# A change to a kernel

A Trainium2 kernel in raw Bass. Each change is traced through the code before it is run; then its result is given, and at the end why.

## The inputs

From the reference program:

~~~python
kernel_name = 'mk_adaln_ffn_d1_seqx_r4_7f282e'
_drawn_inputs = setup_inputs
def setup_inputs(seed: int=0):
    np.random.seed(seed)
    _w = jnp.asarray
    def _rec_inputs():
        import jax
        import jax.numpy as jnp
        _rk = jax.random.key(seed)
        x = -7.109e-05 + 0.9999 * jax.random.normal(jax.random.fold_in(_rk, 1), (32, 64, 1024), jnp.float32)
        _lenS = 64 - jax.random.randint(jax.random.fold_in(_rk, 7), (32,), 0, max(1, 64 // 4) + 1, jnp.int32)
        _lenS2 = 64 - jax.random.randint(jax.random.fold_in(_rk, 8), (32,), 0, max(1, 64 // 4) + 1, jnp.int32)
        itok_B_0_15 = jax.random.randint(jax.random.fold_in(_rk, 11), (32,), 0, 16, jnp.int32)
        return (x, itok_B_0_15)
    x, itok_B_0_15 = _rec_inputs()
    def _L0_cond_setup():
        import jax, jax.numpy as jnp
        import numpy as np
        B, C, T = (64, 64, 1024)
        S, D = (16, 64)
        key = jax.random.key(seed)
        k1, k2, k3 = jax.random.split(key, 3)
        x = jax.random.normal(k1, (B, C, T), dtype=jnp.float32)
        condition = jax.random.randint(k2, (B,), 0, S, dtype=jnp.int64)
        bound = float(np.sqrt(6.0 / C))
        weights = jax.random.uniform(k3, (S, C, D), dtype=jnp.float32, minval=-bound, maxval=bound)
        return {'x': x, 'condition': condition, 'weights': weights}
    _L0_cond_all = _L0_cond_setup()
    _L0_cond_in = {k: v for k, v in _L0_cond_all.items() if k in ('weights',)}
    del _L0_cond_all
    def _L0_ffn_setup():
        import jax, jax.numpy as jnp
        import numpy as np
        B, S, D, F = (4, 512, 1024, 4096)
        key = jax.random.key(seed)
        k = jax.random.split(key, 5)
        scale_in = 1.0 / np.sqrt(D)
        scale_out = 1.0 / np.sqrt(F)
        return {'input': jax.random.normal(k[0], (B, S, D), dtype=jnp.float32), 'inter_w': jax.random.normal(k[1], (D, F), dtype=jnp.float32) * scale_in, 'inter_b': jax.random.normal(k[2], (F,), dtype=jnp.float32) * 0.02, 'output_w': jax.random.normal(k[3], (F, D), dtype=jnp.float32) * scale_out, 'output_b': jax.random.normal(k[4], (D,), dtype=jnp.float32) * 0.02}
    _L0_ffn_all = _L0_ffn_setup()
    _L0_ffn_in = {k: v for k, v in _L0_ffn_all.items() if k in ('inter_w', 'inter_b', 'output_w', 'output_b')}
    del _L0_ffn_all
    return {'x': x, 'itok_B_0_15': itok_B_0_15, 'L0_cond_weights': _L0_cond_in['weights'], 'L0_ffn_inter_w': _L0_ffn_in['inter_w'], 'L0_ffn_inter_b': _L0_ffn_in['inter_b'], 'L0_ffn_output_w': _L0_ffn_in['output_w'], 'L0_ffn_output_b': _L0_ffn_in['output_b']}
def setup_inputs(seed=0):
    import zlib
    import numpy as np
    out = dict(_drawn_inputs(seed))
    spreads = {}
    factors = {'L0_ffn_inter_b': 5.585, 'L0_ffn_output_b': 3.976}
    for name, (base, spread) in spreads.items():
        noise = np.random.default_rng([zlib.crc32(name.encode()), seed]).standard_normal(out[name].shape)
        drawn = base * np.exp(spread * noise) if base else spread * noise
        out[name] = jnp.asarray(drawn.astype(out[name].dtype))
    for name, factor in factors.items():
        out[name] = (out[name] * factor).astype(out[name].dtype)
    return out
~~~

## The kernel

This version passes the check below. Parts that the changes do not touch are left out, as marked.

~~~python
from contextlib import ExitStack
import concourse.bass as bass
from concourse import mybir
F32 = mybir.dt.float32
F32R = mybir.dt.float32r
I32 = mybir.dt.int32
ALU = mybir.AluOpType
ACT = mybir.ActivationFunctionType
P = 128
BANK = 512
KIB = 1024
BASE = 1152
PRODUCTS = 7
FRESH = (0, 1, 5)
ROLE = (0, 1, 0, 1, 0, 1, 0)
RANK = 26
TARGETS = ((("10", 1),), (("01", 1),), (("30", -1),), (("00", 1), ("30", 1)), (("00", -1),),
           (("31", 1),), (("30", 1), ("31", 1)), (("21", -1),), (("01", -1),), (("31", -1),),
           (("20", -1), ("30", -1), ("31", -1)), (("30", -1),), (("10", 1), ("31", 1)), (), (("00", -1),), (("20", -1),),
           (("00", 1), ("01", 1), ("10", -1), ("11", -1)), (("01", -1), ("11", 1)), (("10", 1), ("11", 1)), (("21", 1),),
           (("20", 1),), (("00", -1), ("30", -1)), (("11", -1), ("21", 1)), (("11", -1), ("21", 1)), (("10", -1),),
           (("21", -1),))
FRESH2 = (0, 1, 6, 7, 8, 10, 17, 18, 19, 20, 21, 25)
P_PART = (0, 1, 15, 16, 4, None, 3, None, 5, None, 6, 7, None, None, 8, 6, 9, 10, 11, 12, None, 2, 13, 12, 14, 13)
Q_PART = (None, None, None, None, None, 0, None, 1, None, 2, 3, 4, 3, 5, None, 6, None, 3, 7, 8, 7, None, 7, None, None, 9)
P_PARTS, Q_PARTS = 17, 10
SUM_0 = (15, 16, 4)
SUM_2 = (3,)
BUFFER = (0, 1, 0, 0, 3, 0, 2, 0, 1, 2, 0, 6, 5, 2, 1, 4, 3, 0, 2, 5, 0, 3, 0, 2, 1, 0)
MIX = {2: 0, 3: 1, 6: 2, 5: 3, 7: 4, 9: 5, 10: 6, 11: 7, 13: 8, 17: 9, 14: 10, 18: 11, 20: 12, 21: 13, 22: 14, 23: 15, 24: 16, 25: 17}
B2_LATER = {"10": 12, "01": 8}
def adds(t):
    return 2 * sum(len(TARGETS[u]) for u in range(t + 1))
def build(nc, x, itok, cond_w, w1, b1, w2, b2, out):
    B, C, D = x.shape
    SETS = cond_w.shape[0]
    F = w1.shape[1]
    PER = P // C
    PASSES = 2
    TILES = B // PER // PASSES
    KB = D // P
    KH = KB // 2
    GROUP = 512
    NG = F // GROUP
    GROUPS = PASSES * NG
    CHUNKS = 2 * PRODUCTS
    S1STEPS = GROUPS * CHUNKS
    KS = NG
    RING = 3
    WARM = 11
    HRING = 5
    PAIRS = RANK * KS // 2
    TB = 4
    NPART = 10
    assert (PER, TILES, KB, NG, PASSES) == (2, 8, 8, 8, 2)
    x_tok = x.rearrange("(h j s) c t -> h (s c) j t", h=PASSES, s=PER)
    out_tok = out.rearrange("(h j s) c t -> h (s c) j t", h=PASSES, s=PER)
    cond_sets = cond_w.rearrange("s c d -> c s d")
    w1_v = w1.rearrange("(k p) f -> p k f", p=P)
    w2_v = w2.rearrange("(g r p) d -> r p g d", r=4, p=P)
    p_mem = nc.dram_tensor("p_mem", [P_PARTS, NG // 2, P, 2, BANK], F32, kind="Internal").ap()
    q_mem = nc.dram_tensor("q_mem", [Q_PARTS, NG // 2, P, 2, BANK], F32, kind="Internal").ap()
    y_raw_mem = nc.dram_tensor("y_raw_mem", [KH, P, 4, BANK], F32, kind="Internal").ap()
    y_mem = nc.dram_tensor("y_mem", [PRODUCTS, P, 2, KH, BANK], F32, kind="Internal").ap()
    with ExitStack() as ctx:
        def at(name, kib, shape, dt=F32):
            return nc.alloc_sbuf_tensor_at(name, [P, *shape], dt, offset=BASE + int(kib * KIB))
        def sem(name):
            return ctx.enter_context(nc.semaphore(name))
        w2_buf = [at(f"w2_buf{i}", k, [KS, BANK]) for i, k in enumerate((0, 16, 32, 48, 96, 128, 200))]
        OUT = {b: at(f"out{b}", k, [TB, BANK]) for b, k in
               (("10", 64), ("01", 72), ("30", 80), ("00", 88), ("31", 144), ("21", 152), ("20", 184), ("11", 192))}
        y = [at(f"y{i}", 16 * i, [2, KH, BANK], F32R) for i in range(PRODUCTS)]
        y_whole = {i: at(f"y_whole{i}", 16 * i + 8, [KH, BANK]) for i in (2, 3, 4, 5, 6)}
        b11 = t1_y = y_whole[2]
        b22 = y_whole[3]
# ... lines 77 to 79 left out
        w1_raw = [at("w1_raw0", 128, [KB, GROUP]), at("w1_raw1", 112, [KB, GROUP])]
        c11, c12, c22, c21 = (at(n, 144 + 4 * i, [2, BANK]) for i, n in enumerate(("c11", "c12", "c22", "c21")))
        g11, g12, g22, g21 = (at(n, 184 + 4 * i, [2, BANK]) for i, n in enumerate(("g11", "g12", "g22", "g21")))
        x1 = [at(f"x1_{j}", k, [D]) for j, k in enumerate((112, 116, 120, 124, 156, 216, 200, 184))]
        lhs = [at(f"lhs{i}", 160 + 4 * i, [2, BANK], F32R) for i in range(RING)]
        rhs = [at(f"rhs{i}", 172 + 4 * i, [2, BANK], F32R) for i in range(RING)]
        s4_w, s1_w, s2_w = (at(n, 172 + 4 * i, [KH, 2 * P]) for i, n in enumerate(("s4_w", "s1_w", "s2_w")))
        x0 = at("x0", 172, [TILES, D])
        y1_stage = [at(f"y1_stage{i}", 188 + 4 * i, [KB, P]) for i in range(2)]
        h_raw = [at(f"h_raw{i}", k, [2, BANK]) for i, k in enumerate((112, 116, 120, 124, 216))]
        part = [at(f"part{i}", 200 + 2 * i, [BANK]) for i in range(NPART)]
        part_second = {8: at("part8_second", 156, [BANK]), 9: at("part9_second", 158, [BANK])}
        y1_in = at("y1_in", 184, [4, BANK])
        y1_out = [at(f"y1_out{i}", 192 + 4 * i, [2, BANK], F32R) for i in range(2)]
        cond_all = at("cond_all", 204, [SETS, C])[0:C]
        wdiag = at("wdiag", 208, [PASSES * TILES, P])
# ... lines 96 to 100 left out
        ps = ctx.enter_context(nc.psum_tensor("ps", [P, 8, BANK], F32))
# ... lines 102 to 106 left out
        x1_in = [sem(f"x1_in{j}") for j in range(TILES)]
        x_in = {b: sem(f"x_in{b}") for b in OUT}
        b2_in = {b: sem(f"b2_in{b}") for b in OUT}
        w1_in = [[sem(f"w1_in{i}{k}") for k in range(2)] for i in range(2)]
        w2_in = [sem(f"w2_in{i}") for i in range(6)]
# ... lines 112 to 121 left out
        summed_0, summed_2 = sem("summed_0"), sem("summed_2")
        out_done, out_ended = sem("out_done"), sem("out_ended")
        ones_made = sem("ones_made")
        wdiag_zero = sem("wdiag_zero")
# ... lines 126 to 131 left out
        tile_done = sem("tile_done")
# ... lines 133 to 151 left out
        mixed = sem("mixed")
        acc_added = sem("acc_added")
        y1_t = sem("y1_t")
        y1_split = sem("y1_split")
        block = ctx.enter_context(nc.Block())
        def by_runs(columns):
            return columns.rearrange("p (b a) -> p a b", a=2)
        def runs(kept):
            return kept.rearrange("p (a b) -> p a b", a=2)
        def by_pairs(kept):
            return kept.rearrange("p (a b) -> p b a", a=2)
        def blk(b):
            return slice(b * P, (b + 1) * P)
        def step1(n, c):
            return n * CHUNKS + c
        def step2(t, q=0):
            return S1STEPS + t * KS + q
        def rhs_n(t, q=0):
            return t * KS + q
        def columns_of(n):
            return n if n < NG else 2 * NG - 1 - n
        def raw_of(n):
            return columns_of(n) % 2
        def w1_loads(n, k):
            if n <= NG:
                return min(n, NG - 1) // 2 + 1
            return NG // 2 + (n - NG + 1) // 2 - (k if n % 2 else 0)
        def sums_up_to(n):
            return n + 1 if n < NG else n
        def bank1(n, role, p):
            return 4 * (n % 2) + 2 * role + p
        def bank2(t, tb):
            return 4 * (t % 2) + tb
        def w1_part(n, c):
            i, p = divmod(c, 2)
            raw = w1_raw[raw_of(n)]
            lo, hi = slice(p * P, (p + 1) * P), slice((2 + p) * P, (3 + p) * P)
            return (raw[:, 0:KH, lo], s1_w[:, :, lo], s2_w[:, :, lo], s4_w[:, :, lo],
                    raw[:, 0:KH, hi], raw[:, KH:KB, lo], raw[:, KH:KB, hi])[i]
        def split1(s, part):
            return lhs[s % RING][:, part, :].rearrange("p (k f) -> p k f", k=KH)
        def w2_part(t, q):
            return w2_buf[BUFFER[t]][:, q, :]
        def h_part(t, q):
            return h_raw[(t * KS + q) // 2 % HRING][:, q % 2, :]
        def summed(n):
            return P_PART[2 * n // KS] is not None and Q_PART[2 * n // KS] is not None
        def sums(n):
            return sum(summed(i) for i in range(n % HRING, n + 1, HRING))
        def sum_tiles(n):
            return (c11, c12) if n % 2 == 0 else (c12, c11)
        def blocks(n):
            return (*sum_tiles(n), c22, c21) if n < NG - 1 else (g11, g12, g22, g21)
        def part_of(k, n):
            return part_second[k] if n >= NG and k in part_second else part[k]
        def kept(k, n):
            first, second = {4: (32, 16), 7: (16, 0), 8: (32, 0)}.get(k, (16, 16))
            return first * min(n, NG) + second * max(n - NG, 0)
        def wait_kept(engine, k, n):
            if n > NG and k == 8:
                engine.wait_ge(summed_0, 16 * len(SUM_0) * (n - NG))
            elif n > NG and k == 7:
                engine.wait_ge(summed_2, 16 * len(SUM_2) * (n - NG))
            elif n > 0:
                engine.wait_ge(part_kept[k], kept(k, n))
        def y1_item(n, c):
            slot = 6 * (n - 1) + c // 2 - 1
            kb, i = divmod(slot, PRODUCTS + 2)
            return kb * PRODUCTS + i - 2 if 0 < n < NG - 1 and c in range(2, CHUNKS, 2) and i >= 2 else None
        ALL_ACT, ALL_DVE = 10, 6
        BEHIND = (1, 1, 3, 3, 5, 5, 7, 9)
        def which(engine, i):
            return engine.value_load(itok_sb[0:1, i:i + 1], min_val=0, max_val=SETS - 1)
        def pick(i, number):
            j, s = divmod(i, PER)
            rows = slice(s * C, (s + 1) * C)
            return wdiag[rows, j:j + 1, rows], cond_all[:, bass.ds(number, 1), :]
        def out_of(dram, b):
            i, n = int(b[0]), int(b[1])
            return dram[i // 2, :, TB * (i % 2):TB * (i % 2 + 1), n * BANK:(n + 1) * BANK]
        ENDS = (slice(0, BANK // 2), slice(BANK // 2, BANK))
        LAST = RANK - 1
        ADDED = adds(LAST - 1)
        @block.sync
        def _(sp):
            def load_w1(n):
                i, g = raw_of(n), columns_of(n)
                if n == NG + 1:
                    sp.wait_ge(lhs_lo, step1(NG - 2, CHUNKS))
                    cols = slice(2 * P, GROUP)
                    sp.dma_start(w1_raw[i][:, 0:KH, cols],
                                 w1_v[:, 0:KH, g * GROUP + cols.start:g * GROUP + cols.stop]).then_inc(w1_in[i][0], 16)
                    return
                if n >= 2:
                    sp.wait_ge(lhs_lo, step1(n - 2, CHUNKS))
                for k in range(2):
                    cols = slice(0, GROUP)
                    if n == 0 and k == 0:
                        sp.dma_start(w1_raw[0][:, 0:KH, 0:2 * P], w1_v[:, 0:KH, 0:2 * P]).then_inc(a11_in, 16)
                        cols = slice(2 * P, GROUP)
                    sp.dma_start(w1_raw[i][:, k * KH:(k + 1) * KH, cols],
                                 w1_v[:, k * KH:(k + 1) * KH, g * GROUP + cols.start:g * GROUP + cols.stop]).then_inc(w1_in[i][k], 16)
            def keep(mem, i, n, tile, done):
                g = columns_of(n)
                sp.dma_start(mem[i, g // 2, :, g % 2, :], tile).then_inc(done, 16)
            def keep_part(mem, i, n, k):
                sp.wait_ge(part_made[k], n + 1)
                keep(mem, i, n, part_of(k, n)[:], part_kept[k])
            def keep_first(n, c):
                h11, h12, h22, h21 = blocks(n)
                if c == 0:
                    sp.wait_ge(c12_gelu, 2 * n + 2)
                    keep(p_mem, 13, n, h12[:, 1, :], c12_kept)
                    sp.wait_ge(c22_gelu, 2 * n + 2)
                    keep(p_mem, 14, n, h22[:, 1, :], c22_kept)
                if c == 1:
# ... lines 268 to 307 left out
            def keep_y1(item):
                kb, i = divmod(item, PRODUCTS)
                sp.wait_ge(y1_split, item + 1)
                sp.dma_start(y_mem[i][:, :, kb, :], y1_out[item % 2][:].bitcast(F32)).then_inc(y1_kept[item % 2], 16)
                if i == PRODUCTS - 1 and kb + 1 < KH:
                    sp.dma_start(y1_in[:], y_raw_mem[kb + 1]).then_inc(y1_back, 16)
            def load_y(i):
                if i == 0:
                    for k in range(2):
                        sp.wait_ge(y1_kept[k], 16 * KH * PRODUCTS // 2)
                sp.wait_ge(step_done, step1(NG - 1, 2 * i + 2))
                sp.dma_start(y[i][:].bitcast(F32), y_mem[i]).then_inc(y_in[i], 16)
            def load_h(n):
                t, u = divmod(n, KS // 2)
                if n >= HRING:
                    sp.wait_ge(lhs_lo, step2(0, 2 * (n - HRING) + 2))
                mem, i = (p_mem, P_PART[t]) if P_PART[t] is not None else (q_mem, Q_PART[t])
                sp.dma_start(h_raw[n % HRING][:], mem[i, u]).then_inc(h_in[n % HRING], 16)
            def load_w2(z, b):
                r, n = int(b[0]), int(b[1])
                sp.dma_start(w2_buf[z][:], w2_v[r][:, :, n * BANK:(n + 1) * BANK]).then_inc(w2_in[z], 16)
            def load_x(b):
                sp.dma_start(OUT[b][:], out_of(x_tok, b)).then_inc(x_in[b], 16)
            def store(b):
                sp.dma_start(out_of(out_tok, b), OUT[b][:]).then_inc(out_done, 16)
            sp.dma_start(cond_all[:, 0:SETS // 2], cond_sets[:, 0:SETS // 2]).then_inc(cond_in, 16)
            for j in range(2):
                sp.dma_start(x0[:, j, 0:BANK], x_tok[0, :, j, 0:BANK]).then_inc(x0_half[j], 16)
                sp.dma_start(x0[:, j, BANK:D], x_tok[0, :, j, BANK:D]).then_inc(x0_in[j], 16)
            for j in range(2, TILES):
                sp.dma_start(x0[:, j, :], x_tok[0, :, j, :]).then_inc(x0_in[j], 16)
# ... lines 339 to 343 left out
            for j in range(TILES):
                sp.wait_ge(y1_taken, 2 * (j + 1))
                n, cols = j // TB, blk(j % TB)
                for k in range(2):
                    sp.dma_start(y_raw_mem[:, :, 2 * k + n, cols].rearrange("k p t -> p k t"),
                                 y1_stage[j % 2][:, k * KH:(k + 1) * KH, :]).then_inc(y1_staged[j % 2], 16)
                if j == TB:
                    load_w1(1)
            for n in range(GROUPS):
                for c in range(CHUNKS):
# ... lines 354 to 364 left out
                    if (n, c) == (1, 2):
                        for i in range(2):
                            sp.wait_ge(y1_staged[i], 32 * TB)
                        sp.dma_start(y1_in[:], y_raw_mem[0]).then_inc(y1_back, 16)
                    if y1_item(n, c) is not None:
# ... lines 370 to 389 left out
            for n in range(HRING, PAIRS):
# ... lines 391 to 443 left out
                if n == 52:
                    load_x("11")
                if n == 60:
                    sp.wait_ge(acc_added, adds(12))
                    store("31")
                if n == 73:
                    sp.wait_ge(rhs_lo, rhs_n(16, KS))
                    sp.wait_ge(mixed, 4 * (MIX[18] + 1))
                    load_w2(3, "11")
                if n == 77:
                    sp.wait_ge(rhs_lo, rhs_n(17, KS))
                    load_w2(0, "10")
                if n == 80:
                    sp.wait_ge(acc_added, adds(17))
                    store("01")
                if n == 86:
                    sp.wait_ge(mixed, 4 * (MIX[20] + 1))
                    load_w2(4, "30")
                if n == 91:
                    sp.wait_ge(acc_added, adds(20))
                    store("20")
                if n == 96:
                    sp.wait_ge(acc_added, adds(21))
                    store("00")
                    store("30")
                load_h(n)
            sp.wait_ge(acc_added, adds(23))
            store("11")
            sp.wait_ge(acc_added, adds(24))
            store("10")
            for tb in range(TB):
                sp.wait_ge(acc_added, ADDED + 2 + tb)
                cols = slice(0, BANK) if tb < TB - 1 else ENDS[0]
                sp.dma_start(out_of(out_tok, "21")[:, tb, cols], OUT["21"][:, tb, cols]).then_inc(out_done, 16)
            sp.wait_ge(out_done, 16 * (7 + TB))
            sp.wait_ge(out_ended, 16)
        @block.gpsimd
        def _(pool):
            nc.gpsimd.memset(wdiag[0:C, :, C:P], 0.0).then_inc(wdiag_zero, 1)
            nc.gpsimd.memset(wdiag[C:P, :, 0:C], 0.0).then_inc(wdiag_zero, 1)
            pool.wait_ge(itok_in, 16)
            number = which(pool, 0)
            pool.wait_ge(cond_in, 32)
            for i in range(0, TILES * PER, 3):
                to, of = pick(i, which(pool, i) if i > 0 else number)
                nc.gpsimd.tensor_copy(to, of).then_inc(picked[0], 1)
            pool.wait_ge(picked[0], 6)
            def picks1(first_j, end_j):
                for i in range((TILES + first_j) * PER, (TILES + end_j) * PER):
                    to, of = pick(i, which(pool, i))
                    nc.gpsimd.tensor_copy(to, of).then_inc(picked1, 1)
                pool.wait_ge(picked1, end_j * PER)
            def sum_part(i, n, k, done):
                g = columns_of(n)
                pool.dma_start(p_mem[i, g // 2, :, g % 2, :], part_of(k, n)[:], accum_op=ALU.add).then_inc(done, 16)
            def sum_0(n):
                if n == NG:
                    for k in (4, 6, 8):
                        wait_kept(pool, k, NG)
                pool.wait_ge(part_made[8], n + 1)
                for i in SUM_0:
                    sum_part(i, n, 8, summed_0)
            def sum_2(n):
                pool.wait_ge(part_made[7], n + 1)
                for i in SUM_2:
                    sum_part(i, n, 7, summed_2)
            picks1(0, TILES)
            for n in range(NG, GROUPS):
                sum_0(n)
                sum_2(n)
            def add_b2(b):
                cols = slice(int(b[1]) * BANK, (int(b[1]) + 1) * BANK)
                if b in B2_LATER:
                    pool.wait_ge(acc_added, adds({"10": 0, "01": 1}[b]))
                else:
                    pool.wait_ge(x_in[b], 16)
                for tb in range(TB):
                    pool.dma_start(OUT[b][:, tb, :], b2[cols].partition_broadcast(P), accum_op=ALU.add).then_inc(b2_in[b], 16)
            def add_second(n):
                t, u = divmod(n, KS // 2)
                pool.wait_ge(h_in[n % HRING], 16 * (n // HRING + 1))
                pool.dma_start(h_raw[n % HRING][:], q_mem[Q_PART[t], u], accum_op=ALU.add).then_inc(h_sum[n % HRING], 16)
            for b in ("30", "00", "31", "01", "21", "20", "10"):
                add_b2(b)
            for k in range(NPART):
                wait_kept(pool, k, GROUPS)
            pool.wait_ge(g11_kept, 16 * NG)
            for n in range(PAIRS):
                if n == 60:
                    add_b2("11")
                if summed(n):
                    add_second(n)
        @block.tensor
        def _(pe):
            def cond(n):
                for j in range(n * TB, (n + 1) * TB):
                    pe.wait_ge(x0_half[j] if j < 2 else x0_in[j], 16)
                    for e in range(3):
                        pe.wait_ge(picked[e], len(range(e, PER * (j + 1), 3)))
                    for kb in range(KB):
                        if j < 2 and kb == KH:
                            pe.wait_ge(x0_in[j], 16)
                        if j == TB:
                            pe.wait_ge(kept_dve if kb % 2 else kept_act, kb // 2 + 1)
                        last = nc.tensor.matmul(ps[:, kb, blk(j - n * TB)], x0[:, j, blk(kb)], wdiag[:, j, :],
                                                start=True, stop=True)
                        if j == n * TB + TB - 1:
                            last.then_inc(cond_done, 1)
            def cond1(j):
# ... lines 553 to 559 left out
                for kb in range(KB):
                    last = nc.tensor.matmul(ps[:, 4 + 2 * (j % 2) + kb // KH, blk(kb % KH)], x1[j][:, blk(kb)],
                                            wdiag[:, TILES + j, :], start=True, stop=True)
                    if kb % KH == KH - 1:
                        last.then_inc(cond1_done, 1)
            def first(n, c):
                i, p = divmod(c, 2)
                s = step1(n, c)
                bank = bank1(n, ROLE[i], p)
                if i == 0 and n >= 2:
                    pe.wait_ge(c21_gelu, 2 * (n - 2) + p + 1)
# ... lines 571 to 589 left out
                    pe.wait_ge(y_in[i], 16)
                pe.wait_ge(lhs_lo, s + 1)
                hi, lo = split1(s, 0), split1(s, 1)
                for k in range(KH):
                    if (n, p) == (0, 0) and k % 2 == 0:
                        pe.wait_ge(y_split, 2 * i + k // 2 + 1)
                    for u, (w, part) in enumerate(((hi, 0), (hi, 1), (lo, 0))):
                        last = nc.tensor.matmul(ps[:, bank, :], w[:, k, :], by_pairs(y[i][:, part, k, :]),
                                                start=(i in FRESH and k == 0 and u == 0),
                                                stop=(k == KH - 1 and u == 2), skip_group_check=True)
                last.then_inc(step_done, 1)
            def second(t, q):
                s, r = step2(t, q), rhs_n(t, q) % RING
                pe.wait_ge(lhs_lo, s + 1)
                pe.wait_ge(rhs_lo, rhs_n(t, q) + 1)
                for tb in range(TB):
                    if q == 0 and t >= 2 and tb % 2 == 0:
                        pe.wait_ge(acc_added, adds(t - 3) + (tb // 2 + 1) * len(TARGETS[t - 2]))
                    if q == 0 and t < 2 and tb == 0:
                        pe.wait_ge(c21_gelu, 2 * (GROUPS - 1 + t))
                        pe.wait_ge(c11_added, 2 * (GROUPS - 1 + t))
                    for u, (a, w) in enumerate(((0, 0), (0, 1), (1, 0))):
                        last = nc.tensor.matmul(ps[:, bank2(t, tb), :], lhs[s % RING][:, a, blk(tb)], by_pairs(rhs[r][:, w, :]),
                                                start=(t in FRESH2 and q == 0 and u == 0),
                                                stop=(q == KS - 1 and u == 2), skip_group_check=True)
                last.then_inc(step_done, 1)
            def last_two():
                t, q = LAST, KS - 2
                s, r = step2(t, q), rhs_n(t, q)
                pe.wait_ge(lhs_lo, s + 2)
                pe.wait_ge(rhs_lo, r + 2)
                for tb in range(TB):
                    if tb == TB - 1:
                        pe.wait_ge(acc_added, ADDED + 1)
                    for e, cols in enumerate(ENDS if tb == TB - 1 else (slice(0, BANK),)):
                        bank = bank2(t - e, tb)
                        for i in range(2):
                            for u, (a, w) in enumerate(((0, 0), (0, 1), (1, 0))):
                                last = nc.tensor.matmul(ps[:, bank, cols], lhs[(s + i) % RING][:, a, blk(tb)],
                                                        by_pairs(rhs[(r + i) % RING][:, w, :])[:, cols.start // 2:cols.stop // 2, :],
                                                        start=(e == 1 and i == 0 and u == 0),
                                                        stop=(i == 1 and u == 2), skip_group_check=True)
                        last.then_inc(tile_done, 1)
            pe.wait_ge(ones_made, 1)
            for i in range(WARM):
                nc.tensor.matmul(ps[:, i % 2, 0:P], ones[:, 0:P], ones[:, P:2 * P], start=True, stop=True)
            pe.wait_ge(wdiag_zero, 2)
            for n in range(2):
                cond(n)
            for n in range(GROUPS):
                for c in range(CHUNKS):
                    first(n, c)
                    if n == 0:
                        for j in range(TILES):
                            if BEHIND[j] == c:
                                cond1(j)
            for t in range(RANK):
                for q in range(KS if t < LAST else KS - 2):
                    second(t, q)
            last_two()
        @block.scalar
        def _(act):
            def y_keep(n):
                for kb in ((0, 2, 4, 6), (0, 2, 4, 5, 6, 7))[n]:
                    act.wait_ge(cond_done, n * KB + kb + 1)
                    to = ((b11, b12), (b21, b22))[kb // KH][n]
                    nc.scalar.activation(runs(to[:, kb % KH, :]), by_runs(ps[:, kb, :]), ACT.Copy).then_inc(kept_act, 1)
            def y1_take(j):
                for k in range(2):
                    act.wait_ge(cond1_done, 2 * j + k + 1)
                    if j >= 2 and k == 0:
                        act.wait_ge(y1_staged[j % 2], 32 * (j // 2))
                    nc.scalar.activation(y1_stage[j % 2][:, k * KH:(k + 1) * KH, :].rearrange("p k t -> p (k t)"),
                                         ps[:, 4 + 2 * (j % 2) + k, :], ACT.Copy).then_inc(y1_taken, 1)
            def y_high(i):
                for u in range(2):
                    if i in (0, 3, 5):
                        act.wait_ge(kept_act, {0: u + 1, 3: ALL_ACT, 5: ALL_ACT}[i])
                        act.wait_ge(kept_dve, {0: u + 1, 3: ALL_DVE, 5: ALL_DVE}[i])
                    else:
                        act.wait_ge(y_t, 2 * (0, 1, 2, 0, 3, 0, 4)[i] + u - 1)
                    whole = (b11, t1_y, t2_y, b22, t3_y, b21, t4_y)[i]
                    half = slice(2 * u, 2 * u + 2)
                    nc.scalar.activation(y[i][:, 0, half, :], whole[:, half, :], ACT.Copy).then_inc(y_hi, 1)
            def high1(n, c):
                i, p = divmod(c, 2)
                s = step1(n, c)
                if s >= RING:
                    act.wait_ge(step_done, s - RING + 1)
                if i == 0 and n == 0:
                    act.wait_ge(a11_in, 16)
                elif i in (0, 5, 6):
                    act.wait_ge(w1_in[raw_of(n)][i != 0], 16 * w1_loads(n, int(i != 0)))
                else:
                    act.wait_ge(s_made[(None, 0, 1, 3, 2)[i]], sums_up_to(n))
                nc.scalar.activation(split1(s, 0), w1_part(n, c), ACT.Copy).then_inc(lhs_hi, 1)
            def copy1(n, c, p, to, copied):
                act.wait_ge(step_done, step1(n, c) + 1)
                nc.scalar.activation(to[:, p, :], ps[:, bank1(n, ROLE[c // 2], p), :], ACT.Copy).then_inc(copied, 1)
            def gelu(n, m, p, to, of, made):
                col = 4 * columns_of(n) + 2 * m + p
                nc.scalar.activation(to[:, p, :], of, ACT.Gelu_apprx_tanh, bias=b1_col[:, col:col + 1]).then_inc(made, 1)
            def gelu_c11(n, p):
                act.wait_ge(c11_added, 2 * n + p + 1)
                if n >= NG:
                    act.wait_ge(part_made[7], n)
                    act.wait_ge(c11_kept, 32 * NG)
                if n > NG:
                    act.wait_ge(g11_kept, 16 * (n - NG))
                gelu(n, 0, p, blocks(n)[0], sum_tiles(n)[0][:, p, :], c11_gelu)
            def gelu_c21(n, p):
                act.wait_ge(step_done, step1(n, 12 + p) + 1)
                if 0 < n and p == 0:
                    act.wait_ge(part_made[7], n)
                    act.wait_ge(c21_kept, 16 * min(n, NG))
                gelu(n, 1, p, blocks(n)[3], ps[:, bank1(n, 0, p), :], c21_gelu)
            def negate(n, k, of, of_made):
                act.wait_ge(of_made, 2 * n + 2 if k == 8 or n >= NG else 2 * n + 1)
                wait_kept(act, k, n)
                if n == NG:
                    act.wait_ge(c21_kept, 16 * NG)
                nc.scalar.activation(part_of(k, n)[:], of, ACT.Copy, scale=-1.0).then_inc(part_made[k], 1)
            def trail(n, c):
                if c == 0:
                    gelu_c11(n, 0)
                    if n >= NG:
                        negate(n, 9, g22[:, 0, :], c22_gelu)
                if c == 1:
                    gelu_c11(n, 1)
                    gelu_c21(n, 0)
                    if n < NG:
                        negate(n, 8, blocks(n)[0][:, 1, :], c11_gelu)
                if c == 2:
                    gelu_c21(n, 1)
                    if n < NG:
                        negate(n, 9, blocks(n)[3][:, 0, :], c21_gelu)
# ... lines 726 to 766 left out
            def high2(t, q):
                s, r, n = step2(t, q), rhs_n(t, q) % RING, rhs_n(t, q) // 2
                act.wait_ge(step_done, s - RING + 1)
                act.wait_ge(h_in[n % HRING], 16 * (n // HRING + 1))
                if summed(n):
                    act.wait_ge(h_sum[n % HRING], 16 * sums(n))
                nc.scalar.activation(lhs[s % RING][:, 0, :], h_part(t, q), ACT.Copy).then_inc(lhs_hi, 1)
                if t in MIX:
                    act.wait_ge(mixed, 4 * MIX[t] + q // 2 + 1)
                elif q == 0:
                    act.wait_ge(w2_in[BUFFER[t]], {0: 16, 1: 16, 4: 16, 8: 32, 12: 16, 15: 32, 16: 32, 19: 16}[t])
                nc.scalar.activation(runs(rhs[r][:, 0, :]), by_runs(w2_part(t, q)), ACT.Copy).then_inc(rhs_hi, 1)
            def y1_high(kb, i):
                item = kb * PRODUCTS + i
                if i == 0:
                    act.wait_ge(y1_back, 16 * (kb + 1))
                if i in (1, 2, 4, 6):
                    act.wait_ge(y1_t, 4 * kb + {1: 1, 2: 2, 4: 3, 6: 4}[i])
                if item >= 2:
                    act.wait_ge(y1_kept[item % 2], 16 * (item // 2))
                nc.scalar.activation(runs(y1_out[item % 2][:, 0, :]), by_runs(y1_in[:, (0, 0, 0, 3, 1, 2, 2)[i], :]), ACT.Copy).then_inc(y1_hi, 1)
# ... lines 788 to 792 left out
            act.wait_ge(itok_in, 16)
            number = which(act, 1)
            act.wait_ge(cond_in, 32)
            for i in range(1, TILES * PER, 3):
                to, of = pick(i, which(act, i) if i > 1 else number)
                nc.scalar.activation(to, of, ACT.Copy).then_inc(picked[1], 1)
            y_keep(0)
            y_high(0)
            high1(0, 0)
            high1(0, 1)
            y_keep(1)
            y_high(1)
            for n in range(GROUPS):
                for c in range(CHUNKS):
                    if n > 0 or c >= 2:
                        high1(n, c)
                    if (n, c) == (0, 3):
                        y1_take(0)
                        y1_take(1)
                    if n == 0 and c in (3, 5, 7, 8, 10):
                        y_high({3: 2, 5: 3, 7: 4, 8: 5, 10: 6}[c])
                    if n == 0:
                        for j in range(2, TILES):
                            if BEHIND[j] + 3 == c:
                                y1_take(j)
                    if n > 0:
                        trail(n - 1, c)
                    within(n, c)
                    if y1_item(n, c) is not None:
                        y1_high(*divmod(y1_item(n, c), PRODUCTS))
            for t in range(RANK):
                for q in range(KS):
                    high2(t, q)
                    if t == 0:
                        trail(GROUPS - 1, q)
            act.wait_ge(acc_added, ADDED + TB + 2)
            act.dma_start(out_of(out_tok, "21")[:, TB - 1, ENDS[1]], OUT["21"][:, TB - 1, ENDS[1]]).then_inc(out_ended, 16)
        @block.vector
        def _(dve):
            def y_keep(n):
                for kb in ((1, 3, 5, 7), (1, 3))[n]:
                    dve.wait_ge(cond_done, n * KB + kb + 1)
                    to = ((b11, b12), (b21, b22))[kb // KH][n]
                    nc.vector.tensor_copy(runs(to[:, kb % KH, :]), by_runs(ps[:, kb, :])).then_inc(kept_dve, 1)
            def y_low(i):
                whole = (b11, t1_y, t2_y, b22, t3_y, b21, t4_y)[i]
                for u in range(2):
                    dve.wait_ge(y_hi, 2 * i + u + 1)
                    half = slice(2 * u, 2 * u + 2)
                    nc.vector.tensor_tensor(y[i][:, 1, half, :], whole[:, half, :], y[i][:, 0, half, :].bitcast(F32),
                                            ALU.subtract).then_inc(y_split, 1)
            def t1_sum(u):
                dve.wait_ge(kept_act, KH + 1 + u)
                dve.wait_ge(kept_dve, KH + 1 + u)
                half = slice(2 * u, 2 * u + 2)
                nc.vector.tensor_tensor(t1_y[:, half], b12[:, half], b11[:, half], ALU.subtract).then_inc(y_t, 1)
            def y_sum(to, a, b):
                for u in range(2):
                    half = slice(2 * u, 2 * u + 2)
                    nc.vector.tensor_tensor(to[:, half], a[:, half], b[:, half], ALU.subtract).then_inc(y_t, 1)
            def low1(n, c):
                s = step1(n, c)
                dve.wait_ge(lhs_hi, s + 1)
                nc.vector.tensor_tensor(split1(s, 1), w1_part(n, c), split1(s, 0).bitcast(F32),
                                        ALU.subtract).then_inc(lhs_lo, 1)
            def sum_w1(n, k):
                raw = w1_raw[raw_of(n)]
                a11, a12 = raw[:, 0:KH, 0:2 * P], raw[:, KH:KB, 0:2 * P]
                a21, a22 = raw[:, 0:KH, 2 * P:4 * P], raw[:, KH:KB, 2 * P:4 * P]
                if n > 0 and k in (1, 2, 4):
                    dve.wait_ge(lhs_lo, step1(n - 1, {1: 4, 2: 6, 4: 8}[k]))
                if k == 1:
# ... lines 865 to 867 left out
                    for half in range(2):
                        dve.wait_ge(w1_in[raw_of(n)][half], 16 * w1_loads(n, half))
                    nc.vector.tensor_tensor(s1_w[:], a21, a22, ALU.add).then_inc(s_made[0], 1)
                if k == 2:
                    dve.wait_ge(s_made[0], sums_up_to(n))
                    nc.vector.tensor_tensor(s2_w[:], s1_w[:], a11, ALU.subtract).then_inc(s_made[1], 1)
                if k == 4:
                    dve.wait_ge(s_made[1], sums_up_to(n))
                    nc.vector.tensor_tensor(s4_w[:], a12, s2_w[:], ALU.subtract).then_inc(s_made[3], 1)
                if k == 3:
                    dve.wait_ge(s_made[0], sums_up_to(n))
                    nc.vector.tensor_tensor(a21, a11, a21, ALU.subtract).then_inc(s_made[2], 1)
            def sums_within(n, c):
                if n == 0 and c in (2, 4, 6):
                    sum_w1(0, {2: 2, 4: 4, 6: 3}[c])
                if n == 0 and c in (12, 13):
                    sum_w1(1, c - 11)
                if n == 1 and c in (1, 4):
                    sum_w1(1, {1: 4, 4: 3}[c])
                if 0 < n < GROUPS - 1 and n != NG - 1 and c in (6, 7, 8, 10):
                    sum_w1(n + 1, {6: 1, 7: 2, 8: 4, 10: 3}[c])
            def add1(n, c, p, tile, added):
                dve.wait_ge(step_done, step1(n, c) + 1)
                bank = bank1(n, ROLE[c // 2], p)
                nc.vector.tensor_tensor(tile[:, p, :], ps[:, bank, :], tile[:, p, :], ALU.add).then_inc(added, 1)
            def add_c11(n, p):
                dve.wait_ge(s1_copied, 2 * n + p + 1)
                add1(n, 10 + p, p, sum_tiles(n)[0], c11_added)
            def begin(k, n, a, b, op):
                wait_kept(dve, k, n)
                nc.vector.tensor_tensor(part_of(k, n)[:], a, b, op).then_inc(part_begun, 1)
            def combine(k, n, a, b, op):
                wait_kept(dve, k, n)
                nc.vector.tensor_tensor(part_of(k, n)[:], a, b, op).then_inc(part_made[k], 1)
            def trail_first(n, c):
                q11, q12, q22, q21 = blocks(n)
# ... lines 904 to 960 left out
            def within(n, c):
                if c in (9, 10):
                    p = c - 9
                    dve.wait_ge(s2_copied, 2 * n + p + 1)
                    add1(n, 6 + p, p, sum_tiles(n)[1], c12_added)
                if c in (11, 12):
                    p = c - 11
                    dve.wait_ge(p5_copied, 2 * n + p + 1)
                    add1(n, 8 + p, p, c22, c22_added)
                if c == 13:
                    add_c11(n, 0)
            def low2(t, q):
                s, r = step2(t, q), rhs_n(t, q) % RING
                dve.wait_ge(lhs_hi, s + 1)
                nc.vector.tensor_tensor(lhs[s % RING][:, 1, :], h_part(t, q), lhs[s % RING][:, 0, :].bitcast(F32),
                                        ALU.subtract).then_inc(lhs_lo, 1)
                dve.wait_ge(rhs_hi, rhs_n(t, q) + 1)
                nc.vector.tensor_tensor(runs(rhs[r][:, 1, :]), by_runs(w2_part(t, q)), runs(rhs[r][:, 0, :]).bitcast(F32),
                                        ALU.subtract).then_inc(rhs_lo, 1)
            def add2(t, i):
# ... lines 981 to 986 left out
                elif t == B2_LATER.get(b) or fresh:
                    dve.wait_ge(b2_in[b], 16 * TB)
                to, of = OUT[b][:, 2 * u:2 * u + 2, :], ps[:, bank2(t, 2 * u):bank2(t, 2 * u) + 2, :]
                if sign > 0:
                    nc.vector.tensor_tensor(to, of, to, ALU.add).then_inc(acc_added, 1)
                else:
                    nc.vector.tensor_tensor(to, to, of, ALU.subtract).then_inc(acc_added, 1)
            def mix(t, u, to, a, b, op):
                pair = slice(2 * u, 2 * u + 2)
                dve.wait_ge(mixed, 4 * MIX[t] + u)
                nc.vector.tensor_tensor(w2_buf[to][:, pair], w2_buf[a][:, pair], w2_buf[b][:, pair], op).then_inc(mixed, 1)
            def mix_w2(w, u):
                if w == 0:
# ... lines 1000 to 1043 left out
            def beside(w, i):
                if w > 0 and i < 2 * len(TARGETS[w - 1]):
                    add2(w - 1, i)
                if (w, i) in ((11, 6), (11, 7), (12, 2), (12, 3)):
                    mix(13, (w - 11) * 2 + i % 2, 2, 2, 0, ALU.add)
                if i >= 4:
                    mix_w2(w, i - 4)
            def y1_sum(kb, n):
                to, a, b = ((0, 1, 0), (0, 3, 0), (1, 3, 1), (2, 2, 0))[n]
                if n == 0:
                    dve.wait_ge(y1_back, 16 * (kb + 1))
                if n in (1, 3):
                    dve.wait_ge(y1_t, 4 * kb + (1 if n == 1 else 3))
                if n in (0, 1, 3):
                    dve.wait_ge(y1_split, kb * PRODUCTS + (1, 2, 0, 6)[n])
                nc.vector.tensor_tensor(y1_in[:, to, :], y1_in[:, a, :], y1_in[:, b, :], ALU.subtract).then_inc(y1_t, 1)
            def y1_low(kb, i):
                item = kb * PRODUCTS + i
                dve.wait_ge(y1_hi, item + 1)
                o = y1_out[item % 2]
                nc.vector.tensor_tensor(runs(o[:, 1, :]), by_runs(y1_in[:, (0, 0, 0, 3, 1, 2, 2)[i], :]), runs(o[:, 0, :]).bitcast(F32),
                                        ALU.subtract).then_inc(y1_split, 1)
            nc.vector.memset(ones[:], 1.0).then_inc(ones_made, 1)
            dve.wait_ge(itok_in, 16)
            number = which(dve, 2)
            dve.wait_ge(cond_in, 32)
            for i in range(2, TILES * PER, 3):
                to, of = pick(i, which(dve, i) if i > 2 else number)
                nc.vector.tensor_copy(to, of).then_inc(picked[2], 1)
            dve.wait_ge(b1_in, 16)
            for k in range(P // 32):
                rows = slice(32 * k, 32 * (k + 1))
                nc.vector.transpose(b1_col[rows, :], b1_rows[0:F // P, rows]).then_inc(b1_ready, 1)
            y_keep(0)
            y_low(0)
# ... lines 1079 to 1089 left out
                    sums_within(n, c)
                    if n == 0:
                        if c == 3:
                            dve.wait_ge(kept_act, ALL_ACT)
                            dve.wait_ge(y_t, 2)
                            y_sum(t2_y, b22, t1_y)
                            y_low(2)
                        if c == 5:
                            y_sum(t3_y, b22, b12)
                            y_low(3)
                        if c == 7:
                            y_low(4)
                            y_sum(t4_y, b21, t2_y)
                        if c in (9, 11):
                            y_low({9: 5, 11: 6}[c])
                    if 0 < n <= NG:
                        trail_first(n - 1, c)
                    elif n > NG:
                        trail_second(n - 1, c)
                    within(n, c)
                    if y1_item(n, c + 1) is not None:
                        kb, i = divmod(y1_item(n, c + 1), PRODUCTS)
                        if i in (1, 2, 4, 6):
                            y1_sum(kb, {1: 0, 2: 1, 4: 2, 6: 3}[i])
                    if y1_item(n, c) is not None:
                        y1_low(*divmod(y1_item(n, c), PRODUCTS))
            for t in range(RANK):
                for q in range(KS):
                    low2(t, q)
                    if t == 0:
                        trail_second(GROUPS - 1, q)
                    if t > 0 or q >= 2:
                        beside(*divmod(rhs_n(t, q) - 2, KS))
            last_block = OUT["21"]
            dve.wait_ge(step_done, step2(LAST, KS - 2))
            nc.vector.tensor_tensor(last_block[:, TB - 1, ENDS[1]], last_block[:, TB - 1, ENDS[1]],
                                    ps[:, bank2(LAST, TB - 1), ENDS[1]], ALU.subtract).then_inc(acc_added, 1)
            for tb in range(TB - 1):
                dve.wait_ge(tile_done, tb + 1)
                nc.vector.tensor_tensor(last_block[:, tb, :], last_block[:, tb, :], ps[:, bank2(LAST, tb), :],
                                        ALU.subtract).then_inc(acc_added, 1)
            for e, cols in enumerate(ENDS):
                dve.wait_ge(tile_done, TB + e)
                nc.vector.tensor_tensor(last_block[:, TB - 1, cols], last_block[:, TB - 1, cols],
                                        ps[:, bank2(LAST - e, TB - 1), cols], ALU.subtract).then_inc(acc_added, 1)
_INS = ["x", "itok_B_0_15", "L0_cond_weights", "L0_ffn_inter_w", "L0_ffn_inter_b", "L0_ffn_output_w", "L0_ffn_output_b"]
def kernel(**inputs):
    import numpy as _np
    import concourse.bacc as _bacc
    from concourse import mybir as _mybir
    from concourse.bass_utils import run_bass_kernel_spmd as _run
    nc = _bacc.Bacc("TRN2", target_bir_lowering=False, num_devices=1, dynamic_dma_scratch_size=1024)
    arrays, args = {}, []
    for name in _INS:
        a = _np.ascontiguousarray(inputs[name])
        arrays[f"in_{name}_dram"] = a
        args.append(nc.dram_tensor(f"in_{name}_dram", a.shape, _mybir.dt.from_np(a.dtype), kind="ExternalInput").ap())
    out = nc.dram_tensor("out_dram", arrays["in_x_dram"].shape, F32, kind="ExternalOutput").ap()
    build(nc, *args, out)
    r = _run(nc, [arrays], core_ids=[0])
    return r.results[0]["out_dram"]
~~~

## The check

Each version is built for the chip and then run in the instruction-level simulator with its race detector on. The run must end, and the outputs must be finite and agree with the reference within bounds. A version can fail by a data race, a semaphore race, a deadlock, NaN or inf, wrong values, a read of memory that it has not written, or a refusal by the build. The simulator fills memory that was never written with NaN and refuses most reads of bytes that still belong to an earlier tile. The race detector takes semaphore waits and drains, with what follows from them, as order. Queue order serves between TensorE's matmuls and transposes, except in the row-tile case below; on another engine it does not order a compute instruction's write after an earlier compute instruction's read, whatever the distance. It also counts as data races, when nothing orders them, two engines on one PSUM bank and 32-partition quadrant, reads included; two matmuls from different row tiles of one tiling mode into one bank and quadrant; and two Pool instructions in which different Q7 cores both read or both write the same 16 partitions, the cores being counted from each operand's start partition. A wait on an engine's compute instruction covers its earlier compute instructions. Most reads of SBUF or PSUM bytes last written under another tensor's name are refused, padding included.

## Change 1, to the kernel above

~~~diff
--- before.py
+++ after.py
@@ -229,7 +229,8 @@
         def out_of(dram, b):
             i, n = int(b[0]), int(b[1])
             return dram[i // 2, :, TB * (i % 2):TB * (i % 2 + 1), n * BANK:(n + 1) * BANK]
-        ENDS = (slice(0, BANK // 2), slice(BANK // 2, BANK))
+        ENDS = (slice(0, BANK // 2), slice(BANK // 2, 3 * BANK // 4), slice(3 * BANK // 4, BANK))
+        SECOND = slice(BANK // 2, BANK)
         LAST = RANK - 1
         ADDED = adds(LAST - 1)
         @block.sync
@@ -476,7 +477,7 @@
                 cols = slice(0, BANK) if tb < TB - 1 else ENDS[0]
                 sp.dma_start(out_of(out_tok, "21")[:, tb, cols], OUT["21"][:, tb, cols]).then_inc(out_done, 16)
             sp.wait_ge(out_done, 16 * (7 + TB))
-            sp.wait_ge(out_ended, 16)
+            sp.wait_ge(out_ended, 32)
         @block.gpsimd
         def _(pool):
             nc.gpsimd.memset(wdiag[0:C, :, C:P], 0.0).then_inc(wdiag_zero, 1)
@@ -622,12 +623,12 @@
                     if tb == TB - 1:
                         pe.wait_ge(acc_added, ADDED + 1)
                     for e, cols in enumerate(ENDS if tb == TB - 1 else (slice(0, BANK),)):
-                        bank = bank2(t - e, tb)
+                        bank = (bank2(t, tb), bank2(t - 1, tb), bank2(t - 1, tb - 1))[e]
                         for i in range(2):
                             for u, (a, w) in enumerate(((0, 0), (0, 1), (1, 0))):
                                 last = nc.tensor.matmul(ps[:, bank, cols], lhs[(s + i) % RING][:, a, blk(tb)],
                                                         by_pairs(rhs[(r + i) % RING][:, w, :])[:, cols.start // 2:cols.stop // 2, :],
-                                                        start=(e == 1 and i == 0 and u == 0),
+                                                        start=(e > 0 and i == 0 and u == 0),
                                                         stop=(i == 1 and u == 2), skip_group_check=True)
                         last.then_inc(tile_done, 1)
             pe.wait_ge(ones_made, 1)
@@ -825,8 +826,9 @@
                     high2(t, q)
                     if t == 0:
                         trail(GROUPS - 1, q)
-            act.wait_ge(acc_added, ADDED + TB + 2)
-            act.dma_start(out_of(out_tok, "21")[:, TB - 1, ENDS[1]], OUT["21"][:, TB - 1, ENDS[1]]).then_inc(out_ended, 16)
+            for e in (1, 2):
+                act.wait_ge(acc_added, ADDED + TB + 1 + e)
+                act.dma_start(out_of(out_tok, "21")[:, TB - 1, ENDS[e]], OUT["21"][:, TB - 1, ENDS[e]]).then_inc(out_ended, 16)
         @block.vector
         def _(dve):
             def y_keep(n):
@@ -1122,8 +1124,8 @@
                         beside(*divmod(rhs_n(t, q) - 2, KS))
             last_block = OUT["21"]
             dve.wait_ge(step_done, step2(LAST, KS - 2))
-            nc.vector.tensor_tensor(last_block[:, TB - 1, ENDS[1]], last_block[:, TB - 1, ENDS[1]],
-                                    ps[:, bank2(LAST, TB - 1), ENDS[1]], ALU.subtract).then_inc(acc_added, 1)
+            nc.vector.tensor_tensor(last_block[:, TB - 1, SECOND], last_block[:, TB - 1, SECOND],
+                                    ps[:, bank2(LAST, TB - 1), SECOND], ALU.subtract).then_inc(acc_added, 1)
             for tb in range(TB - 1):
                 dve.wait_ge(tile_done, tb + 1)
                 nc.vector.tensor_tensor(last_block[:, tb, :], last_block[:, tb, :], ps[:, bank2(LAST, tb), :],
@@ -1131,7 +1133,7 @@
             for e, cols in enumerate(ENDS):
                 dve.wait_ge(tile_done, TB + e)
                 nc.vector.tensor_tensor(last_block[:, TB - 1, cols], last_block[:, TB - 1, cols],
-                                        ps[:, bank2(LAST - e, TB - 1), cols], ALU.subtract).then_inc(acc_added, 1)
+                                        ps[:, (bank2(LAST, TB - 1), bank2(LAST - 1, TB - 1), bank2(LAST - 1, TB - 2))[e], cols], ALU.subtract).then_inc(acc_added, 1)
 _INS = ["x", "itok_B_0_15", "L0_cond_weights", "L0_ffn_inter_w", "L0_ffn_inter_b", "L0_ffn_output_w", "L0_ffn_output_b"]
 def kernel(**inputs):
     import numpy as _np
~~~

### Trace

1. The hunks in order.
 - `ENDS` becomes three slices, 0:256, 256:384 and 384:512. `SECOND` is 256:512.
 - SP's last wait on `out_ended` goes from 16 to 32.
 - In `last_two`, the bank for tb = 3 comes from a tuple of three, and `start` holds for `e > 0`. This touches PSUM banks and `tile_done`.
 - ACT's tail issues two stores of `OUT["21"]`, waiting on `acc_added` and raising `out_ended`.
 - The early DVE subtraction uses `SECOND` on both operands.
 - The final DVE loop runs three times with a tuple of banks, using `tile_done` and `acc_added`.

2. Slices and shapes. `BANK` is 512, so `3 * BANK // 4` is 384. The three pieces cover 0:512 with no gap or overlap. `SECOND` equals the old `ENDS[1]`, so the early subtraction touches the same bytes as before. The other printed users of `ENDS` are SP's `ENDS[0]`, still 0:256, and the ACT and DVE tails, which are changed. Whether an omitted line names `ENDS` cannot be seen, and nothing is guessed.

3. Banks. `LAST` is 25 and `bank2(t, tb)` is 4*(t%2)+tb. Product 25 holds banks 4 to 7, and product 24 holds 0 to 3. For tb = 3 the tuple gives e=0: bank 7, e=1: `bank2(24, 3)` = 3, e=2: `bank2(24, 2)` = 2. For tb = 0 only e = 0 runs. The tuple also evaluates `bank2(24, -1)` = -1, but this is a plain integer that no index uses. The DVE tuple reads `(bank2(25,3), bank2(24,3), bank2(24,2))` = (7, 3, 2), which matches the PE for every piece.

4. Is bank 2 free when the PE starts in it? Its last contents are tile 2 of product 24, which `add2(24, i)` reads on DVE in `beside(25, i)` for i = 0, 1. `TARGETS[24]` is `(("10", -1),)`, giving two adds. The PE runs `pe.wait_ge(acc_added, ADDED + 1)` before any tb = 3 matmul, with `ADDED = adds(24)`. The count passes `adds(24)` only once both adds are done, and the +1 is the `SECOND` subtraction. Parts of `add2` are left out, but its printed increments are on `acc_added`, one per call, from the one engine that raises it. Bank 2 is therefore drained, and so is bank 3.

5. Written bits. The Trainium skill's PSUM page says that `first_mm` clears the bits of the whole 2 KiB bank on the quadrants written, and keeps the data.
 - e=1: the first matmul (i=0, u=0) has start in bank 3, columns 256:384. The other five accumulate on the same columns.
 - e=2: the same in bank 2, columns 384:512.
 Could one start erase the other's partial sum? The two pieces lie in different banks, so it cannot. Sharing bank 3 would also have meant a DVE read beside a PE write, and that does not arise. e=0 has no start and goes on accumulating in bank 7 over columns 0:256, whose bits have been set since `second(25, 0)`, product 25 being in `FRESH2`.

6. Arithmetic for columns 256:512. The `SECOND` subtraction removes q = 0..5 from bank 7. It waits for `step_done` at `step2(25, 6)`, which is `S1STEPS + 206`. `second(25, 5)` is step index `S1STEPS + 205`, and its completion makes the count 206, so all six steps are in. The remaining q = 6, 7 arrive through banks 3 and 2 and are subtracted once each. The `TARGETS[25]` sign is -1, which agrees with `ALU.subtract`. Nothing is counted twice: bank 7's columns 256:512 receive no further matmul.

7. Moving operand. `by_pairs(rhs...)` has shape [128, 256, 2], with columns in natural order. e=1 takes 128:192, so 64*2 = 128 columns from column 256. e=2 takes 192:256, so 128 columns from column 384. The outputs are 128 wide, which fits one bank. Each inner run of 2 is intact. The operands are the same F32R tiles; the width of 128 alone is new, and the Trainium skill states no lower bound on N.

8. `tile_done` counts. tb = 0, 1, 2 raise it to 1, 2, 3. The pieces e = 0, 1, 2 raise it to 4, 5, 6, as `last.then_inc` is inside the e loop. DVE waits 1, 2, 3 and then `TB + e` = 4, 5, 6. Each is reachable, and each is met only by its own matmul, since the skill says matmuls complete in program order.

9. `acc_added` counts. `SECOND` gives ADDED+1. tb = 0..2 give +2, +3, +4. e = 0, 1, 2 give +5, +6, +7. SP waits `ADDED + 2 + tb` = +2..+5, and at tb = 3 stores columns 0:256, which were written at +5. ACT waits `ADDED + TB + 1 + e` = +6 for e=1 and +7 for e=2. Both land exactly on the piece stored, and no wait exceeds +7.

10. Same-engine read after write on DVE. `SECOND` writes 256:512, and the e=1 and e=2 subtractions read halves of it. Could these run unordered? e=1 waits for `tile_done` 5. That increment comes from a matmul issued after `pe.wait_ge(acc_added, ADDED + 1)`, so `SECOND` had completed. e=2 waits for 6, by the same chain. The `SECOND` read of values from product 23 is also ordered: `second(25, 0)` waits `adds(22) + 2*2` = `adds(23)` at tb = 2, ahead of the `step_done` that DVE waits for.

11. PSUM collisions in the tail. While the PE writes bank 3, DVE may be reading bank 4, 5, 6 or 7. While it writes bank 2, DVE may be reading 4 to 7 or 3. No pair coincides: bank 3 is read only after `tile_done` 5 and is not written again, and bank 2 only after 6. `SECOND` reads bank 7 while the PE may write 4, 5, 6; bank 7 is written only after ADDED+1.

12. Stores. ACT's first DMA reads `OUT["21"]` columns 256:384 of tile 3 while DVE may write 384:512, so the bytes are disjoint. The DRAM pieces are disjoint too. SP's 0:256 store is disjoint from both. The two DMAs share `out_ended`, and the skill's DMA page warns that a shared semaphore can be filled early by a later DMA. Here the only wait is for 32, the full sum of both, so no intermediate value is used. `out_done` keeps 7 + 4 stores, as before.

13. Ring slots. `last_two` reads lhs and rhs slots for steps 6 and 7 of product 25. After q = 7 no `high2` or `low2` writes follow, so a longer tail exposes no slot to reuse.

14. Weighing. Counts, banks, start flags and slices agree on PE, DVE, ACT and SP. The riskiest new access is the starting matmul into bank 2 after product 24. It is closed by `pe.wait_ge(acc_added, ADDED + 1)`, which covers both `add2(24)` reads. What remains is a builder rule on narrow F32R matmuls, and nothing printed supports one. The forecast is a pass.

Verdict before the run: it passes the check (chance of passing: 95 in 100).

### Result

The version passed the check. It also gave the right result on a Trainium2 chip.

## Why change 1 passed

A near version failed with a data race:

~~~text
PsumBankConflict: PSUM bank conflict (core 0): DVE READ(ps) and the earlier PE WRITE(ps) both use PSUM bank 3, partitions 0-31, and nothing orders them: the earlier instruction is PE instruction #5335 and engine DVE is only synchronized with PE instructions through #5329.
Prior Instruction I-7886 :  PE Matmult out=[dt.float32@ps_set+1920:[[4096, 128], [1, 128]]] in=[dt.float32r@rhs0_97_set+192:[[1024, 128], [1, 64], [256, 2]], dt.float32r@lhs2_96_set+896:[[1024, 128], [1, 128]]] start_tensor_calc=False stop_tensor_calc=True tile_size=(128, 128) tile_position=(0, 0)  update:S[tile_done]++1
[cut]
~~~

From that version to this one:

~~~diff
--- before.py
+++ after.py
@@ -624,5 +624,5 @@
                         pe.wait_ge(acc_added, ADDED + 1)
                     for e, cols in enumerate(ENDS if tb == TB - 1 else (slice(0, BANK),)):
-                        bank = bank2(t - min(e, 1), tb)
+                        bank = (bank2(t, tb), bank2(t - 1, tb), bank2(t - 1, tb - 1))[e]
                         for i in range(2):
                             for u, (a, w) in enumerate(((0, 0), (0, 1), (1, 0))):
@@ -1134,5 +1134,5 @@
                 dve.wait_ge(tile_done, TB + e)
                 nc.vector.tensor_tensor(last_block[:, TB - 1, cols], last_block[:, TB - 1, cols],
-                                        ps[:, bank2(LAST - min(e, 1), TB - 1), cols], ALU.subtract).then_inc(acc_added, 1)
+                                        ps[:, (bank2(LAST, TB - 1), bank2(LAST - 1, TB - 1), bank2(LAST - 1, TB - 2))[e], cols], ALU.subtract).then_inc(acc_added, 1)
 _INS = ["x", "itok_B_0_15", "L0_cond_weights", "L0_ffn_inter_w", "L0_ffn_inter_b", "L0_ffn_output_w", "L0_ffn_output_b"]
 def kernel(**inputs):
~~~

The easiest break is DVE draining one piece while PE writes the next. For e=1, DVE waits for `tile_done` 5, which covers the matmuls through e=1 but none of e=2, and then reads bank 3. The six e=2 matmuls may still be running. Here they go to `bank2(t - 1, tb - 1)` = 2, and DVE reads that bank only after `tile_done` 6.

In the near version `bank2(t - min(e, 1), tb)` gave bank 3 for both pieces. Its message fits: the output offset 1920 is 3*512 + 384, and the moving offset 192 is the e=2 slice, so #5335 is the last e=2 matmul. DVE was synchronized only through #5329, six earlier, hence the end of e=1. The message does not print the reading instruction; it is likely the e=1 subtraction.

Disjoint columns do not help: the check's rule and the PSUM skill page both count bank and 32-partition quadrant.

Bank 2 is free because `pe.wait_ge(acc_added, ADDED + 1)` comes after both adds of product 24. The new `start=(e > 0 and i == 0 and u == 0)` replaces its old contents. On a chip the near version's overlap risks `PSUM_COLLISION` and wrong data (not run).

The trace in hindsight. The forecast was right. Step 11 decided it: bank 3 is read only after `tile_done` 5 and not written again, bank 2 only after 6; step 5 had already named the shared-bank danger. Step 2 is false in "The other printed users of `ENDS` are SP's `ENDS[0]`", plus the ACT and DVE tails: `last_two` also uses it, in `enumerate(ENDS if tb == TB - 1 ...)`, as step 3 in effect traces. Step 6 also slips in "makes the count 206": `step_done` counts the first-phase steps too, so it stands at `S1STEPS` + 206 = 430, which is the value DVE waits for, and the conclusion holds. Recounted and correct: banks 7, 3, 2; `tile_done` 4, 5, 6; `acc_added` up to ADDED+7; 7 + 4 stores. Step 4 leaned partly on the left-out lines of `add2`. The passing run settles the doubt about 128-wide F32R matmuls for the builder, and the reported chip result does so for the chip.

To carry over. When a final tile is split into pieces that DVE drains while PE computes the next piece, check that each piece still being written has a different PSUM bank from the one being read; separate columns of one bank are not enough.
